# A change to a kernel

A Trainium2 kernel in raw Bass. Each change is traced through the code before it is run; then its result is given, and at the end why.

## The inputs

The reference program's inputs, by name, type and shape:

~~~text
x: float32 [8, 128, 512]
itok_B_3_7: int32 [8]
itok_Bx16_0_63: int32 [8, 16]
itok_B_207_1644: int32 [8]
L0_cond_weight: float32 [8, 512, 512]
L0_attn_wq: float32 [512, 512]
L0_attn_wk: float32 [512, 128]
L0_attn_wv: float32 [512, 128]
L0_attn_wo: float32 [512, 512]
L0_cond2_Wq: float32 [4096, 512]
L0_cond2_Wk: float32 [1024, 512]
L0_cond2_Wv: float32 [1024, 512]
L0_cond2_Wo: float32 [512, 4096]
L0_cond2_q_norm_w: float32 [128]
L0_cond2_k_norm_w: float32 [128]
L0_cond2_k_cache: float32 [64, 32, 8, 128]
L0_cond2_v_cache: float32 [64, 32, 8, 128]
L0_ffn_gate: float32 [8, 16]
L0_ffn_kernel: float32 [512, 512]
L0_ffn_bias: float32 [512]
L0_ffn_lora_A: float32 [16, 32, 512]
L0_ffn_lora_B: float32 [16, 512, 32]
L0_ffn_lora_A_shared: float32 [32, 512]
L0_ffn_lora_B_shared: float32 [512, 32]
~~~

## The kernel

This version passes the check below. Parts that the changes do not touch are left out, as marked.

~~~python
from contextlib import ExitStack
import numpy as np
import concourse.bass as bass
from concourse import mybir
F32 = mybir.dt.float32
R32 = mybir.dt.float32r
BF16 = mybir.dt.bfloat16
I32 = mybir.dt.int32
ALU = mybir.AluOpType
ACT = mybir.ActivationFunctionType
AX = mybir.AxisListType
P = 128
B = 8
D = 512
C = D // P
H1, KV1, HD1 = 32, 8, 16
R1 = H1 // KV1
QKV1 = (H1 + 2 * KV1) * HD1
SCALE1 = HD1 ** -0.5
STEPS = B * KV1
H2, KV2, HD2 = 32, 8, 128
R2 = H2 // KV2
PAGES, PAGE, PAGES_ROW = 64, 32, 16
CACHED = PAGE * PAGES_ROW
KEYS = CACHED + P
KC = KEYS // P
SCALE2 = 1.0 / float(np.sqrt(HD2))
EPS = 1e-6
QC = R2 * HD2
WC = QC + 2 * HD2
GROUPS = KV2 * B
HALF = HD2 // 2
N_LORA, RANK = 16, 32
GJ = 8
LFLAT = D * RANK // GJ
MASKED = -1e30
LOWEST = -3e38
MAGIC_ROUND = 12582912.0
TWO_PI_PARTS = (6.28125, 0.0019350051879882812, 3.019916050561733e-07)
PI_SAFE = 3.1415925
RSQRT_MAGIC = 0x5F3759DF
def build_program(nc, I, out):
    ctx = ExitStack()
    with ctx:
        def sb(name, shape, dt=F32, scope=ctx):
            return scope.enter_context(nc.sbuf_tensor(name, shape, dt))
        def sem(name):
            return ctx.enter_context(nc.semaphore(name))
        x1_dram = nc.dram_tensor("x1_dram", [B, P, D], F32, kind="Internal").ap()
        tabs_dram = nc.dram_tensor("tabs_dram", [B, P, 4 * HD2], F32, kind="Internal").ap()
        aeff_dram = nc.dram_tensor("aeff_dram", [GJ, B, LFLAT], F32, kind="Internal").ap()
        beff_dram = nc.dram_tensor("beff_dram", [GJ, B, LFLAT], F32, kind="Internal").ap()
        bank = [ctx.enter_context(nc.psum_tensor(f"bank{i}", [P, 512], F32)) for i in range(4, 8)]
        pair = [ctx.enter_context(nc.psum_tensor(f"pair{i}", [P, 2, 512], F32)) for i in range(2)]
        b0, b1, b2, b3 = (pair[0][:, 0, :], pair[0][:, 1, :], pair[1][:, 0, :], pair[1][:, 1, :])
        b4, b5, b6, b7 = (t[:, :] for t in bank)
        xT_h = sb("xT_h", [P, C, B * P], R32)
        xT_l = sb("xT_l", [P, C, B * P], R32)
# ... lines 59 to 67 left out
        lw_raw = s1("lw_raw", [P, C, D])
        lw_h, lw_l = s1("lw_h", [P, C, D], R32), s1("lw_l", [P, C, D], R32)
        wa_h, wa_l = s1("wa_h", [P, C, QKV1], R32), s1("wa_l", [P, C, QKV1], R32)
        wo_h, wo_l = s1("wo_h", [P, C, D], R32), s1("wo_l", [P, C, D], R32)
        xr = [s1(f"xr{k}", [P, C, P]) for k in range(2)]
# ... lines 73 to 78 left out
        causal = s1("causal", [P, P])
        ids = s1("ids", [1, B], I32)
        lens_i = s1("lens_i", [P, B], I32)
        pos = s1("pos", [P, B])
        tok_no = s1("tok_no", [P, 1])
        inv_freq = s1("inv_freq", [P, HALF])
        qw, kw = s1("qw", [P, HD2]), s1("kw", [P, HD2])
        gate_bd = s1("gate_bd", [P, GJ * B])
        acc_flat = acc2[:, :, :].rearrange("p b d -> p (b d)")
        AN = B * HALF
# ... lines 89 to 91 left out
        LH = LFLAT // 2
        la = kv[0][:, :, :].rearrange("p c n -> p (c n)")
        leff = kv[1][0:GJ * B, :, :].rearrange("p c n -> p (c n)")
        raw = ExitStack()
        w_raw, wo_raw = sb("w_raw", [P, C, QKV1], F32, raw), sb("wo_raw", [P, C, D], F32, raw)
        raw.close()
        qT = [s1(f"qT{k}", [P, H1 // 2, P], R32) for k in range(2)]
        kT = [s1(f"kT{k}", [P, KV1 // 2, P], R32) for k in range(2)]
# ... lines 100 to 156 left out
        def ev(name):
            if name not in sems:
                sems[name] = sem(name)
            return sems[name]
        counted = {}
        def after(eng, ins, name, n=1):
            counted[name] = counted.get(name, 0) + n
            ins.then_inc(ev(name), n)
            eng.wait_ge(ev(name), counted[name])
        def wait(eng, name, n):
            if n >= 1:
                eng.wait_ge(ev(name), n)
        def f32(ap):
            return ap.bitcast(F32)
        def split_mm(pe, o, pairs, part=0, parts=1):
            size = len(pairs) // parts
            for n in range(size * part, size * (part + 1)):
                ah, al, bh, bl = pairs[n]
                pe.matmul(o, ah, bh, start=(n == 0), stop=False)
                pe.matmul(o, ah, bl, start=False, stop=False)
                last = pe.matmul(o, al, bh, start=False, stop=(n == len(pairs) - 1))
            return last
        def st_constants(who, e):
            if who == "sp":
                e.dma_start(ids[:, :], I["lora_ids"]).then_inc(ev("ld_ids"), 16)
                e.dma_start(page_ids[:, :], I["page_ids"]).then_inc(ev("ld_pages"), 16)
                e.dma_start(lens_i[:, :], I["lens"].partition_broadcast(P)).then_inc(ev("ld_small"), 16)
                e.dma_start(inv_freq[:, :], I["inv_freq"].partition_broadcast(P)).then_inc(ev("ld_small"), 16)
                e.dma_start(qw[:, :], I["q_norm_w"].partition_broadcast(P)).then_inc(ev("ld_small"), 16)
                e.dma_start(kw[:, :], I["k_norm_w"].partition_broadcast(P)).then_inc(ev("ld_small"), 16)
            if who == "pool":
                after(e, e.memset(ident[:, :], 0.0), "po_setup")
                after(e, e.affine_select(out=ident[:, :], in_=ident[:, :], compare_op=ALU.not_equal,
                                         fill=1.0, base=0, pattern=[[-1, P]], channel_multiplier=1), "po_setup")
                e.tensor_copy(ident_r[:, :], ident[:, :]).then_inc(ev("po_ident"), 1)
                after(e, e.memset(causal[:, :], 0.0), "po_setup")
                e.affine_select(out=causal[:, :], in_=causal[:, :], compare_op=ALU.is_ge, fill=MASKED,
                                base=0, pattern=[[-1, P]], channel_multiplier=1).then_inc(ev("po_causal"), 1)
                e.iota(key_no, pattern=[[1, CACHED]], base=0, channel_multiplier=0,
                       allow_small_or_imprecise_dtypes=True).then_inc(ev("po_iota"), 1)
                e.iota(tok_no[:, :], pattern=[[0, 1]], base=0, channel_multiplier=1,
                       allow_small_or_imprecise_dtypes=True).then_inc(ev("po_iota"), 1)
                e.memset(gate_bd[:, :], 0.0).then_inc(ev("po_gate0"), 1)
                e.memset(key_mask[:, :, CACHED:], 0.0).then_inc(ev("po_mask0"), 1)
        def st_lora_eff(who, e, which):
            src, dst = ((I["lora_a"], aeff_dram), (I["lora_b"], beff_dram))[which // 2]
            half = which % 2
            if who == "sp":
                if which == 0:
                    wait(e, "po_gate0", 1)
                    for j in range(GJ):
                        e.dma_start(gate_bd[N_LORA * j:N_LORA * (j + 1), B * j:B * (j + 1)],
                                    I["gate_t"]).then_inc(ev("ld_gate"), 16)
                wait(e, "pe_leff", 2 * which)
                e.dma_start(la, src[:, LH * half:LH * (half + 1)]).then_inc(ev("ld_la"), 16)
                wait(e, "dv_leff", 2 * (which + 1))
                e.dma_start(dst.rearrange("j b n -> (j b) n")[:, LH * half:LH * (half + 1)], leff)\
                    .then_inc(ev("st_leff"), 16)
            if who == "pe":
                if which == 0:
                    wait(e, "ld_gate", 16 * GJ)
                wait(e, "ld_la", 16 * (which + 1))
                for k in range(2):
                    wait(e, "dv_leff", 2 * which + k - 1)
                    e.matmul((b4, b5)[k][0:GJ * B, :], gate_bd[:, :], la[:, 512 * k:512 * (k + 1)],
                             start=True, stop=True).then_inc(ev("pe_leff"), 1)
            if who == "dve":
                wait(e, "st_leff", 16 * which)
                for k in range(2):
                    wait(e, "pe_leff", 2 * which + k + 1)
                    e.tensor_copy(leff[:, 512 * k:512 * (k + 1)], (b4, b5)[k][0:GJ * B, :]).then_inc(ev("dv_leff"), 1)
        def st_masks(who, e):
            if who == "dve":
                link = lambda ins: after(e, ins, "dv_tab")
                wait(e, "ld_small", 64)
                wait(e, "po_iota", 2)
                link(e.tensor_copy(lens[:, :], lens_i[:, :]))
                link(e.tensor_scalar(out=pos[:, :], in0=lens[:, :], scalar1=tok_no[:, 0:1], scalar2=None, op0=ALU.add))
                wait(e, "po_mask0", 1)
                for b in range(B):
                    e.tensor_scalar(out=key_mask[:, b, 0:CACHED], in0=key_no, scalar1=lens[:, b:b + 1],
                                    scalar2=MASKED, op0=ALU.is_ge, op1=ALU.mult).then_inc(ev("dv_mask"), 1)
        def st_angles(who, e):
# ... lines 240 to 255 left out
        def st_table(who, e, n):
            w, t = ((qw, 0), (qw, 1), (kw, 0), (kw, 1))[n]
            if who == "dve":
# ... lines 259 to 267 left out
                wait(e, "st_tab", 16 * n)
                for half in range(2):
                    f = cos if t == 0 else (ang, sin)[half]
                    part = half if t == 0 else 1 - half
                    e.tensor_tensor(tab[:, :, HALF * half:HALF * (half + 1)], f,
                                    w[:, HALF * part:HALF * (part + 1)].unsqueeze(1).broadcast_to([P, B, HALF]),
                                    ALU.mult).then_inc(ev("dv_tabn"), 1)
            if who == "sp":
                wait(e, "dv_tabn", 2 * (n + 1))
                e.dma_start(tabs_dram[:, :, HD2 * n:HD2 * (n + 1)].rearrange("b p d -> p b d"),
                            tab).then_inc(ev("st_tab"), 16)
        def st_weights1(who, e, kind):
            raw, hi, lo = ((w_raw, wa_h, wa_l), (wo_raw, wo_h, wo_l))[kind]
            if who == "sp":
                e.dma_start(raw[:, :, :], I[("w_qkv1", "w_o1")[kind]]).then_inc(ev("ld_w1"), 16)
            if who == "dve":
                wait(e, "ld_w1", 32)
                after(e, e.tensor_copy(hi[:, :, :], raw[:, :, :]), "dv_w1h")
                e.tensor_tensor(lo[:, :, :], raw[:, :, :], f32(hi[:, :, :]), ALU.subtract).then_inc(ev("dv_w1"), 1)
        turn_bank = {"p0": b6, "p1": b7, "0": b0, "1": b1, "2": b2}
        bank_uses = {}
        def turn_place(key):
            if key[0] == "pt":
                return f"p{key[1] % 2}"
            return "0" if key[0] == "o" else "2" if key[0] == "tq" and key[2] in (1, 3) else "1"
        def turn(key):
            where = turn_place(key)
            order = bank_uses.setdefault(where, [])
            if key not in order:
                order.append(key)
            return where, order.index(key)
        def turn_claim(pe, key):
            where, n = turn(key)
            wait(pe, f"turn_free_{where}", n)
            return turn_bank[where]
        def filled(e, key):
            if key in bank_uses.get(turn_place(key), ()):
                where, n = turn(key)
                wait(e, f"turn_ready_{where}", n + 1)
        def emptied(e, key):
            if key in bank_uses.get(turn_place(key), ()):
                where, n = turn(key)
                wait(e, f"turn_free_{where}", n + 1)
        def turn_ready(ins, key):
            ins.then_inc(ev(f"turn_ready_{turn(key)[0]}"), 1)
        def turn_read(e, key):
            filled(e, key)
            return turn_bank[turn(key)[0]]
        def turn_done(ins, key):
            ins.then_inc(ev(f"turn_free_{turn(key)[0]}"), 1)
        def evac_split(who, e, key, dst_h, dst_l, name):
            if who == "act":
                t = turn_read(e, key)
                e.activation(dst_h, t, ACT.Copy).then_inc(ev(f"ac_{name}"), 1)
            if who == "dve":
                t = turn_read(e, key)
                counted[name] = counted.get(name, 0) + 1
                wait(e, f"ac_{name}", counted[name])
                ins = e.tensor_tensor(dst_l, t, f32(dst_h), ALU.subtract)
                turn_done(ins, key)
        def flat(ap):
            return ap.rearrange("p a b -> p (a b)")
        def st_load1(who, e, b):
            if who == "sp":
                if b == 0:
                    wait(e, "ld_ids", 16)
                    st_load1.regs = [e.alloc_register(f"lora_id{k}") for k in range(B)]
                    e.load(st_load1.regs, ids[0:1, :])
                wait(e, "po_lw", b)
                w = e.snap(st_load1.regs[b], min_val=0, max_val=7)
                e.dma_start(lw_raw[:, :, :], I["lora_w"][bass.ds(w, 1), :, :, :].rearrange("a p c n -> (a p) c n"))\
                    .then_inc(ev("ld_lw"), 16)
                wait(e, "po_x", b - 1)
                e.dma_start(xr[b % 2][:, :, :], I["x_t"][:, :, P * b:P * (b + 1)]).then_inc(ev(f"ld_xr{b % 2}"), 16)
        def st_loadx(who, e, b):
            if who == "sp":
                wait(e, "dv_x1", b - 1)
                e.dma_start(x_in[b % 2][:, :], I["x"][b, :, :]).then_inc(ev(f"ld_x{b % 2}"), 16)
        def st_split1(who, e, b):
            cols = slice(P * b, P * (b + 1))
            if who == "dve":
                wait(e, "ld_lw", 16 * (b + 1))
                wait(e, "pe_cond", b)
                e.tensor_copy(lw_h[:, :, :], lw_raw[:, :, :]).then_inc(ev("dv_lw"), 1)
                wait(e, f"ld_xr{b % 2}", 16 * (b // 2 + 1))
                e.tensor_copy(xT_h[:, :, cols], xr[b % 2][:, :, :]).then_inc(ev("dv_x"), 1)
            if who == "pool":
                wait(e, "dv_lw", b + 1)
                wait(e, "pe_cond", b)
                e.tensor_tensor(lw_l[:, :, :], lw_raw[:, :, :], f32(lw_h[:, :, :]), ALU.subtract).then_inc(ev("po_lw"), 1)
                wait(e, "dv_x", b + 1)
                e.tensor_tensor(xT_l[:, :, cols], xr[b % 2][:, :, :], f32(xT_h[:, :, cols]), ALU.subtract).then_inc(ev("po_x"), 1)
        def st_cond(who, e, b, part):
            cols = slice(P * b, P * (b + 1))
            if who == "pe":
                wait(e, "po_lw", b + 1)
                wait(e, "po_x", b + 1)
                wait(e, "dv_x1", b - 2)
                last = split_mm(e, b0, [(xT_h[:, c, cols], xT_l[:, c, cols], lw_h[:, c, :], lw_l[:, c, :])
                                        for c in range(C)], part, 2)
                if part == 1:
                    last.then_inc(ev("pe_cond"), 1)
            if who == "act" and part == 1:
                wait(e, "pe_cond", b + 1)
                filled(e, ("h", b - 1))
                e.activation(h_sb[:, :], b0, ACT.Copy).then_inc(ev("ac_h"), 1)
        def st_hT(who, e, b):
            if who == "pe":
                wait(e, "ac_h", b + 1)
                t = turn_claim(e, ("h", b))
                for c in range(C):
                    last = e.transpose(t[:, P * c:P * (c + 1)], h_sb[:, P * c:P * (c + 1)], ident[:, :])
                turn_ready(last, ("h", b))
            else:
                if who in ("act", "dve"):
                    wait(e, "pe_qkv", 2 * b)
                evac_split(who, e, ("h", b), flat(hT_h[:, :, :]), flat(hT_l[:, :, :]), "hT")
        def st_q1(who, e, b, part):
            q = b1.rearrange("p (h o d) -> p h o d", h=H1, o=1)
            if who == "pe":
                emptied(e, ("h", b))
                if b == 0:
# ... lines 390 to 399 left out
            if who == "dve" and part == 1:
                wait(e, "ac_qs", b + 1)
                e.tensor_tensor(qs[:, :, 2:4, :], q.broadcast_to([P, H1, 2, HD1]), f32(qs[:, :, 0:2, :]),
                                ALU.subtract).then_inc(ev("dv_qs"), 1)
        def st_kv1(who, e, b):
            k = b2[:, 0:KV1 * HD1].rearrange("p (h o d) -> p h o d", h=KV1, o=1)
# ... lines 406 to 416 left out
            if who == "dve":
                wait(e, "ac_vs", b + 1)
                wait(e, "ac_ks", b + 1)
                e.tensor_tensor(ks[:, :, 1::2, :], k.broadcast_to([P, KV1, 2, HD1]), f32(ks[:, :, 0::2, :]),
                                ALU.subtract).then_inc(ev("dv_ks"), 1)
                e.tensor_tensor(vs[b % 2][:, :, 1, :], v, f32(vs[b % 2][:, :, 0, :]), ALU.subtract).then_inc(ev("dv_vs"), 1)
        def st_tq(who, e, b, k):
            key = ("tq", b, k)
            src = flat(ks[:, :, :, :].rearrange("p h f d -> p h (f d)")) if k == 4 else \
                flat(qs[:, :, :, :].rearrange("p h f d -> p h (f d)"))[:, 512 * k:512 * (k + 1)]
            if who == "pe":
# ... lines 428 to 434 left out
                for j in range(4):
                    last = e.transpose(t[:, P * j:P * (j + 1)], src[:, P * j:P * (j + 1)], ident_r[:, :])
                turn_ready(last, key)
            if who == ("act", "dve")[k % 2]:
                dst = kT[b % 2][:, :, :] if k == 4 else qT[b % 2][:, 4 * k:4 * (k + 1), :]
                t = turn_read(e, key)
                wait(e, "pe_s1", 8 * (b - 1))
                if b == 0:
                    wait(e, "dv_w1", 2)
                ins = e.activation(flat(dst), t, ACT.Copy) if who == "act" else e.tensor_copy(flat(dst), t)
                turn_done(ins, key)
        def st_scores1(who, e, b, s):
            n = 8 * b + s
            half, pr = s % 2, s // 2
            rows = slice(64 * half, 64 * (half + 1))
            sc = (b4, b5)[n % 2]
            if who == "pe":
                if s == 0:
                    for k in range(5):
                        emptied(e, ("tq", b, k))
                if n == 0:
                    wait(e, "dv_leff", 8)
                wait(e, "dv_s1", 4 * (n - 1))
                for r in range(R1):
                    last = e.matmul(sc[:, P * r:P * (r + 1)], qT[b % 2][rows, 4 * pr + r, :],
                                    kT[b % 2][rows, pr, :], start=True, stop=True)
                last.then_inc(ev("pe_s1"), 1)
        def st_max1(who, e, b, s):
            n = 8 * b + s
            sc = (b4, b5)[n % 2]
            if who == "dve":
                wait(e, "pe_s1", n + 1)
                filled(e, ("pt", n - 2))
                if n == 0:
# ... lines 469 to 474 left out
        def st_exp1(who, e, b, s):
            n = 8 * b + s
            if who == "act":
                wait(e, "dv_s1", 4 * (n + 1))
                wait(e, "dv_inv1", b - 1)
                for r in range(R1):
                    e.activation(p1[n % 2][:, r, :], p1[n % 2][:, r, :], ACT.Exp, bias=nm1[n % 2][:, r:r + 1],
                                 scale=-1.0, accum_out=sum1[b % 2][:, R1 * s + r:R1 * s + r + 1])\
                        .then_inc(ev("ac_exp1"), 1)
        def st_pt1(who, e, b, s):
            n = 8 * b + s
            key = ("pt", n)
            if who == "pe":
                wait(e, "ac_exp1", 4 * (n + 1))
                t = turn_claim(e, key)
                for r in range(R1):
                    last = e.transpose(t[:, P * r:P * (r + 1)], p1[n % 2][:, r, :], ident[:, :])
                turn_ready(last, key)
        def st_pt1_evac(who, e, b, s):
            n = 8 * b + s
            key = ("pt", n)
            if who in ("act", "dve"):
                wait(e, "pe_pv1", n - 1)
                evac_split(who, e, key, flat(pt_h[n % 2][:, :, :]), flat(pt_l[n % 2][:, :, :]), "pt1")
        def st_pv1(who, e, b, s):
            n = 8 * b + s
            if who == "pe":
# ... lines 502 to 508 left out
                for r in range(R1):
                    o = (b3, b2)[s // 4][:, 2 * HD1 * (R1 * (s % 4) + r):][:, 0:2 * HD1]
                    v = vs[b % 2][:, s, :, :].rearrange("p a d -> p (a d)")
                    e.matmul(o, pt_h[n % 2][:, r, :], v, start=True, stop=False)
                    last = e.matmul(o, pt_l[n % 2][:, r, :], v, start=False, stop=True)
                last.then_inc(ev("pe_pv1"), 1)
        def st_osum(who, e, b, half):
            if who == "dve":
                wait(e, "pe_pv1", 8 * b + 4 * (half + 1))
                if half == 0:
                    wait(e, "dv_onorm", b)
                e.tensor_reduce(osum[:, 16 * half:16 * (half + 1), :],
                                (b3, b2)[half].rearrange("p (h a d) -> p h d a", h=16, a=2), AX.X, ALU.add)\
                    .then_inc(ev("dv_osum"), 1)
        def st_onorm(who, e, b):
            if who == "dve":
                wait(e, "ac_exp1", 32 * (b + 1))
                e.reciprocal(inv1[:, :], sum1[b % 2][:, :]).then_inc(ev("dv_inv1"), 1)
                wait(e, "dv_inv1", b + 1)
                wait(e, "dv_osum", 2 * (b + 1))
                filled(e, ("o", b - 1))
                e.tensor_tensor(o_sb[:, :].rearrange("p (h d) -> p h d", h=H1), osum[:, :, :],
                                inv1[:, :].unsqueeze(2).broadcast_to([P, H1, HD1]), ALU.mult)\
                    .then_inc(ev("dv_onorm"), 1)
        def st_oT(who, e, b):
            key = ("o", b)
            if who == "pe":
                wait(e, "dv_onorm", b + 1)
                wait(e, "ac_h", min(b + 3, B))
                t = turn_claim(e, key)
                for c in range(C):
                    last = e.transpose(t[:, P * c:P * (c + 1)], o_sb[:, P * c:P * (c + 1)], ident[:, :])
                turn_ready(last, key)
            else:
                if who in ("act", "dve"):
                    wait(e, "pe_wo1", b)
                evac_split(who, e, key, flat(oT_h[:, :, :]), flat(oT_l[:, :, :]), "oT")
        def st_wo1(who, e, b, part):
            if who == "pe":
                emptied(e, ("o", b))
                last = split_mm(e, b0, [(oT_h[:, c, :], oT_l[:, c, :], wo_h[:, c, :], wo_l[:, c, :])
                                        for c in range(C)], part, 2)
                if part == 1:
                    last.then_inc(ev("pe_wo1"), 1)
            if who == "dve" and part == 1:
# ... lines 554 to 556 left out
                wait(e, f"st_x1_{b % 2}", 16 * (b // 2))
                e.tensor_tensor(x1[b % 2][:, :], b0, x_in[b % 2][:, :], ALU.add).then_inc(ev("dv_x1"), 1)
            if who == "sp" and part == 1:
                wait(e, "dv_x1", b + 1)
                e.dma_start(x1_dram[b, :, :], x1[b % 2][:, :]).then_inc(ev(f"st_x1_{b % 2}"), 16)
        def st_x1T(who, e, b):
            key = ("x1", b)
            cols = slice(P * b, P * (b + 1))
            if who == "pe":
                wait(e, "dv_x1", b + 1)
# ... lines 567 to 570 left out
            elif who in ("act", "dve"):
                t = turn_read(e, key).rearrange("p (c t) -> p c t", c=C)
                if who == "act":
                    wait(e, "pe_cond", b + 1)
                    e.activation(xT_h[:, :, cols], t, ACT.Copy).then_inc(ev("ac_x1T"), 1)
                else:
                    wait(e, "ac_x1T", b + 1)
                    turn_done(e.tensor_tensor(xT_l[:, :, cols], t, f32(xT_h[:, :, cols]), ALU.subtract), key)
        def st_phase2(who, e):
            for order in bank_uses.values():
                emptied(e, order[-1])
            wait(e, "st_x1_0", 16 * (B // 2))
            wait(e, "st_x1_1", 16 * (B // 2))
        def st_load2(who, e, i):
            if who == "sp":
                g, b = divmod(i, B)
                if i == 0:
                    wait(e, "ld_pages", 16)
                    wait(e, "st_tab", 64)
                    wait(e, "st_leff", 64)
                    wait(e, "pe_qkv", 2 * B)
                    st_load2.regs = [e.alloc_register(f"page{k}") for k in range(PAGES_ROW)]
# ... lines 593 to 600 left out
                for k in range(PAGES_ROW):
                    page = e.snap(st_load2.regs[k], min_val=0, max_val=PAGES - 1)
                    j, c = k % (P // PAGE), k // (P // PAGE)
                    e.dma_start(kv[i % 2][PAGE * j:PAGE * (j + 1), c, :],
                                I["kv_cache"][g, bass.ds(page, 1), :, :].rearrange("a p n -> (a p) n"))\
                        .then_inc(ev(f"ld_kv{i % 2}"), 16)
        def st_wload(who, e, g, c, kind):
            if who == "sp":
                if g == 0 and c == 0:
                    wait(e, "pe_qkv", 2 * B)
                wait(e, f"po_wg{kind}", C * g + c)
                e.dma_start((wst, wost)[kind][:, :], (I["w_qkv2"], I["w_o2"])[kind][g, :, c, :])\
                    .then_inc(ev(f"ld_wg{kind}"), 16)
        def st_wsplit(who, e, g, c, kind):
            n = C * g + c
            w = g % 2
            raw, hi, lo = ((wst, wg_h[w], wg_l[w]), (wost, wog_h[w], wog_l[w]))[kind]
            if who == "dve":
                wait(e, f"ld_wg{kind}", 16 * (n + 1))
                wait(e, "pe_wo2" if kind else "pe_kv", B * (g - 1))
                e.tensor_copy(hi[:, c, :], raw[:, :]).then_inc(ev(f"dv_wg{kind}"), 1)
            if who == "pool":
                wait(e, f"dv_wg{kind}", n + 1)
                wait(e, "pe_wo2" if kind else "pe_kv", B * (g - 1))
                e.tensor_tensor(lo[:, c, :], raw[:, :], f32(hi[:, c, :]), ALU.subtract).then_inc(ev(f"po_wg{kind}"), 1)
        def st_proj(who, e, i, part):
            g, b = divmod(i, B)
            w = g % 2
            cols = slice(P * b, P * (b + 1))
            if who == "pe":
                if i == 0:
# ... lines 632 to 637 left out
                if part < 2:
                    for c in range(2 * part, 2 * part + 2):
                        e.matmul(b4, xT_h[:, c, cols], wg_h[w][:, c, 0:QC], start=(c == 0), stop=False)
                        e.matmul(b4, xT_h[:, c, cols], wg_l[w][:, c, 0:QC], start=False, stop=False)
                        last = e.matmul(b4, xT_l[:, c, cols], wg_h[w][:, c, 0:QC], start=False, stop=(c == C - 1))
# ... lines 643 to 671 left out
        def st_squares(who, e, i):
            if who == "act":
# ... lines 674 to 681 left out
                wait(e, "pe_pv", KC * (i - 1))
                e.activation(VN_h[i % 2][:, :], b5[:, HD2:2 * HD2], ACT.Copy).then_inc(ev("ac_vn"), 1)
            if who == "dve":
                wait(e, "ac_vn", i + 1)
# ... lines 686 to 720 left out
        def st_k_scale(who, e, i):
            if who == "dve":
                wait(e, "po_rstd", 2 * i + 1)
                wait(e, "po_rope", i + 1)
                e.tensor_scalar(out=qk[:, R2, :, :], in0=qk[:, R2, :, :], scalar1=rstd[:, R2:R2 + 1], scalar2=None,
                                op0=ALU.mult).then_inc(ev("dv_k_scale"), 1)
        def st_tk(who, e, i):
            if who == "pe":
                wait(e, f"ld_kv{i % 2}", 16 * PAGES_ROW * (i // 2 + 1))
                wait(e, "dv_s2", 4 * i)
                for c in range(CACHED // P):
                    last = e.transpose(b0[:, P * c:P * (c + 1)], kv[i % 2][:, c, 0:HD2], ident[:, :])
                last.then_inc(ev("pe_tk"), 1)
        def st_tk_evac(who, e, i):
            if who == "act":
                wait(e, "pe_tk", i + 1)
                wait(e, "pe_s2", 4 * i)
                e.activation(KT_h[:, 0:CACHED], b0, ACT.Copy).then_inc(ev("ac_kt"), 1)
            if who == "dve":
                wait(e, "ac_kt", i + 1)
                e.tensor_tensor(KT_l[:, 0:CACHED], b0, f32(KT_h[:, 0:CACHED]), ALU.subtract).then_inc(ev("dv_kt"), 1)
        def st_tq2(who, e, i):
            if who == "pe":
                wait(e, "dv_s2", 4 * i)
                wait(e, "po_rope", i + 1)
                for h in range(R2):
                    last = e.transpose(b1[:, P * h:P * (h + 1)], qk[:, h, :, :].rearrange("p a d -> p (a d)"),
                                       ident[:, :])
                last.then_inc(ev("pe_tq"), 1)
        def st_tq2_evac(who, e, i):
            if who == "act":
                wait(e, "pe_s2", 4 * i)
                wait(e, "pe_tq", i + 1)
                e.activation(QT_h[:, :], b1, ACT.Copy).then_inc(ev("ac_qt"), 1)
            if who == "dve":
                wait(e, "ac_qt", i + 1)
                e.tensor_tensor(QT_l[:, :], b1, f32(QT_h[:, :]), ALU.subtract).then_inc(ev("dv_qt"), 1)
        def st_tkn(who, e, i):
            if who == "pe":
                wait(e, "dv_q_rope", 2 * (i + 1))
                wait(e, "ac_sq", 5 * (i + 1))
                wait(e, "dv_k_scale", i + 1)
                e.transpose(b4[:, 0:P], qk[:, R2, :, :].rearrange("p a d -> p (a d)"), ident[:, :])\
                    .then_inc(ev("pe_tkn"), 1)
        def st_tkn_evac(who, e, i):
            if who == "act":
                wait(e, "pe_tkn", i + 1)
                wait(e, "pe_s2", 4 * i)
                e.activation(KT_h[:, CACHED:], b4[:, 0:P], ACT.Copy).then_inc(ev("ac_ktn"), 1)
            if who == "dve":
                wait(e, "ac_ktn", i + 1)
                e.tensor_tensor(KT_l[:, CACHED:], b4[:, 0:P], f32(KT_h[:, CACHED:]), ALU.subtract)\
                    .then_inc(ev("dv_ktn"), 1)
        def st_v(who, e, i):
            if who == "dve":
                wait(e, f"ld_kv{i % 2}", 16 * PAGES_ROW * (i // 2 + 1))
                wait(e, "pe_pv", KC * i - 1)
                e.tensor_copy(V_h[:, :, :], kv[i % 2][:, :, HD2:]).then_inc(ev("dv_vh"), 1)
            if who == "pool":
                wait(e, "dv_vh", i + 1)
                e.tensor_tensor(V_l[:, :, :], kv[i % 2][:, :, HD2:], f32(V_h[:, :, :]), ALU.subtract)\
                    .then_inc(ev("po_vl"), 1)
# ... lines 783 to 819 left out
        def st_norm2(who, e, i, h):
            n = 4 * i + h
            if who == "dve":
                wait(e, "ac_exp2", n + 1)
                wait(e, "po_norm", n - 3)
                e.reciprocal(inv2[:, h:h + 1], sum2[:, h:h + 1]).then_inc(ev("dv_inv2"), 1)
            if who == "pool":
                wait(e, "dv_inv2", n + 1)
                e.tensor_tensor(prob[:, h, :], prob[:, h, :], inv2[:, h:h + 1].broadcast_to([P, KEYS]), ALU.mult)\
                    .then_inc(ev("po_norm"), 1)
        def st_pt(who, e, i, c):
            n = KC * i + c
            t = (b6, b7, b2)[n % 3]
            if who == "pe":
                wait(e, "po_norm", 4 * (i + 1))
                wait(e, "dv_s2", 4 * (i + 1))
                wait(e, "dv_pt", n - 2)
                for h in range(R2):
                    last = e.transpose(t[:, P * h:P * (h + 1)], prob[:, h, P * c:P * (c + 1)], ident[:, :])
                last.then_inc(ev("pe_pt"), 1)
        def st_pt_evac(who, e, i, c):
            n = KC * i + c
            t = (b6, b7, b2)[n % 3]
            if who == "act":
                wait(e, "pe_pt", n + 1)
                wait(e, "pe_pv", n - 2)
                e.activation(PT_h[n % 3][:, :], t, ACT.Copy).then_inc(ev("ac_pt"), 1)
            if who == "dve":
                wait(e, "ac_pt", n + 1)
                e.tensor_tensor(PT_l[n % 3][:, :], t, f32(PT_h[n % 3][:, :]), ALU.subtract).then_inc(ev("dv_pt"), 1)
        def st_pv(who, e, i, c):
            n = KC * i + c
            if who == "pe":
# ... lines 853 to 861 left out
                e.matmul(b5, vh, PT_l[k][:, :], start=False, stop=False)
                e.matmul(b5, vl, PT_h[k][:, :], start=False, stop=(c == KC - 1)).then_inc(ev("pe_pv"), 1)
        def st_o(who, e, i, part):
            if who == part == "act":
                wait(e, "pe_pv", KC * (i + 1))
                wait(e, "pe_wo2", i)
                e.activation(OT_h[:, :], b5, ACT.Copy).then_inc(ev("ac_o"), 1)
            if who == part == "dve":
                wait(e, "ac_o", i + 1)
                e.tensor_tensor(OT_l[:, :], b5, f32(OT_h[:, :]), ALU.subtract).then_inc(ev("dv_o"), 1)
        def st_wo2(who, e, i):
            g, b = divmod(i, B)
            if who == "pe":
                wait(e, "dv_o", i + 1)
                wait(e, "dv_s2", min(4 * (i + 2), 4 * GROUPS))
                if b == 0:
                    wait(e, "po_wg1", C * (g + 1))
                split_mm(e, b3, [(OT_h[:, P * h:P * (h + 1)], OT_l[:, P * h:P * (h + 1)],
                                  wog_h[g % 2][:, h, :], wog_l[g % 2][:, h, :]) for h in range(R2)])\
                    .then_inc(ev("pe_wo2"), 1)
        def st_acc(who, e, i):
            g, b = divmod(i, B)
            if who == "dve":
                wait(e, "pe_wo2", i + 1)
                if g == 0:
                    e.tensor_copy(acc2[:, b, :], b3).then_inc(ev("dv_acc"), 1)
                else:
                    wait(e, "dv_acc", i - B + 1)
                    e.tensor_tensor(acc2[:, b, :], b3, acc2[:, b, :], ALU.add).then_inc(ev("dv_acc"), 1)
        def st_ffn_load(who, e):
            if who == "sp":
# ... lines 893 to 895 left out
                wait(e, "po_wg1", C * KV2)
                wait(e, "st_leff", 64)
                for c in range(C):
                    for s in range(2):
                        e.dma_start(a_eff[64 * s:64 * (s + 1), :, c, 0:RANK],
                                    aeff_dram[2 * c + s, :, :].rearrange("b (p r) -> p b r", r=RANK)).then_inc(ev("ld_f"), 16)
                e.dma_start(a_sh[:, :, :], I["a_shared"]).then_inc(ev("ld_f"), 16)
            if who == "dve":
# ... lines 904 to 906 left out
        def st_ffn_kern(who, e, c):
            if who == "sp":
                wait(e, "po_kern", c)
                e.dma_start(kst[:, :], I["ffn_kernel"][:, c, :]).then_inc(ev("ld_kern"), 16)
            if who == "dve":
                wait(e, "ld_kern", 16 * (c + 1))
                e.tensor_copy(kern_h[:, c, :], kst[:, :]).then_inc(ev("dv_kern"), 1)
            if who == "pool":
                wait(e, "dv_kern", c + 1)
                e.tensor_tensor(kern_l[:, c, :], kst[:, :], f32(kern_h[:, c, :]), ALU.subtract).then_inc(ev("po_kern"), 1)
        def st_ffn_a(who, e, n):
            r = slice(2 * n, 2 * n + 2)
            if who == "dve":
                wait(e, "dv_ash", 1)
                e.tensor_copy(a_h[:, r, :, :], a_eff[:, r, :, :]).then_inc(ev("dv_ah"), 1)
            if who == "pool":
                wait(e, "dv_ah", n + 1)
                e.tensor_tensor(a_l[:, r, :, :], a_eff[:, r, :, :], f32(a_h[:, r, :, :]), ALU.subtract).then_inc(ev("po_al"), 1)
        def st_ffn_b(who, e):
            if who == "sp":
                wait(e, "pe_kv", GROUPS)
                wait(e, "st_leff", 64)
                for j in range(GJ):
                    rj = RANK // GJ
                    e.dma_start(b_eff[rj * j:rj * (j + 1), :, :],
                                beff_dram[j, :, :].rearrange("b (r o) -> r b o", o=D)).then_inc(ev("ld_b"), 16)
                for b in range(B):
                    e.dma_start(b_eff[RANK:2 * RANK, b, :], I["b_shared"]).then_inc(ev("ld_b"), 16)
                    e.dma_start(b_eff[2 * RANK:2 * RANK + 1, b, :], I["bias"]).then_inc(ev("ld_b"), 16)
        def st_ones(who, e):
            if who == "pool":
                wait(e, "pe_wo2", GROUPS)
                for k in range(2):
                    e.memset(axT[k][2 * RANK:2 * RANK + 1, :], 1.0).then_inc(ev("po_ones"), 1)
        def st_ffn_T(who, e, b):
            k = b % 2
            t = (b0, b1)[k]
            if who == "sp":
                if b == 0:
                    wait(e, "dv_k_rope", 2 * GROUPS)
# ... lines 947 to 963 left out
            if who == "dve":
                wait(e, "ac_fT", b + 1)
                e.tensor_tensor(flat(oT3_l[k][:, :, :]), t, f32(flat(oT3_h[k][:, :, :])), ALU.subtract).then_inc(ev("dv_fT"), 1)
        def st_ffn_ax(who, e, b):
            k = b % 2
            if who == "pe":
# ... lines 970 to 975 left out
                wait(e, "ac_ax", b - 1)
                split_mm(e, (b4, b5)[k][:, 0:2 * RANK],
                         [(oT3_h[k][:, c, :], oT3_l[k][:, c, :], a_h[:, b, c, :], a_l[:, b, c, :]) for c in range(C)])\
                    .then_inc(ev("pe_ax"), 1)
            if who == "act":
                wait(e, "pe_ax", b + 1)
                wait(e, "pe_axT", b)
                e.activation(ax[:, :], (b4, b5)[k][:, 0:2 * RANK], ACT.Copy).then_inc(ev("ac_ax"), 1)
        def st_ffn_mm(who, e, b):
            k = b % 2
# ... lines 986 to 1011 left out
        def st_ffn_out(who, e, b):
            k = b % 2
            if who == "pe":
                if b == 0:
                    wait(e, "ld_b", 16 * (GJ + 2 * B))
                    wait(e, "po_ones", 2)
                wait(e, "ac_axT", b + 1)
                e.matmul((b2, b3)[k], axT[k][:, :], b_eff[:, b, :], start=False, stop=True).then_inc(ev("pe_out"), 1)
            if who == "dve":
                wait(e, "pe_out", b + 1)
                wait(e, f"ld_x1_{k}", 16 * (b // 2 + 1))
                wait(e, f"st_y{k}", 16 * (b // 2))
                e.tensor_tensor(y[k][:, :], (b2, b3)[k], x1_in[k][:, :], ALU.add).then_inc(ev("dv_y"), 1)
            if who == "sp":
                wait(e, "dv_y", b + 1)
                e.dma_start(out[b, :, :], y[k][:, :]).then_inc(ev(f"st_y{k}"), 16)
        def st_end(who, e):
            if who == "sp":
                for k in range(2):
                    wait(e, f"st_y{k}", 16 * (B // 2))
        plan = []
        ALL = ("sp", "pool", "dve", "act", "pe")
        def add(f, *a, on=ALL):
            plan.append((f, a, on))
        add(st_constants)
        add(st_load1, 0)
        add(st_weights1, 0)
        add(st_weights1, 1)
        add(st_split1, 0)
        add(st_cond, 0, 0)
        add(st_cond, 0, 1)
        add(st_load1, 1)
        add(st_lora_eff, 0)
        add(st_hT, 0)
        add(st_q1, 0, 0)
        add(st_q1, 0, 1)
        add(st_kv1, 0)
        add(st_loadx, 0)
        add(st_lora_eff, 1)
        add(st_lora_eff, 2)
        add(st_lora_eff, 3)
        add(st_split1, 1)
        add(st_load1, 2)
        for k in range(5):
            add(st_tq, 0, k)
        add(st_scores1, 0, 0)
        add(st_max1, 0, 0)
        add(st_cond, 1, 0, on=("pe",))
        add(st_cond, 1, 1, on=("pe",))
        PE, EVAC = ("pe",), ("act", "dve", "sp")
        parts = {
            0: [(st_hT, 1)],
            1: [(st_q1, 1, 0)],
            2: [(st_q1, 1, 1)],
            3: [(st_oT, -1), (st_kv1, 1)],
            4: [(st_wo1, -1, 0), (st_tq, 1, 0), (st_tq, 1, 1)],
            5: [(st_wo1, -1, 1), (st_tq, 1, 2), (st_tq, 1, 3)],
            6: [(st_cond, 2, 0)],
            7: [(st_x1T, -1), (st_cond, 2, 1)],
        }
        for n in range(STEPS + 9):
            b, s = divmod(n, 8)
            def step(f, k):
                if 0 <= k < STEPS:
                    add(f, *divmod(k, 8))
            def row(f, k, *a, on=ALL):
                if 0 <= k < B:
                    add(f, k, *a, on=on)
            step(st_pt1, n - 1)
            step(st_scores1, n + 1)
            for f, r, *a in parts[(n - 1) % 8]:
                row(f, (n - 1) // 8 + r, *a, on=EVAC)
            step(st_exp1, n)
            step(st_max1, n + 1)
            if s == 2:
                row(st_osum, b - 1, 1)
                row(st_onorm, b - 1)
            if s == 6:
                row(st_osum, b, 0)
                row(st_tq, b + 1, 4, on=PE)
            step(st_pt1_evac, n - 1)
            step(st_pv1, n - 2)
            if s == 6:
                row(st_tq, b + 1, 4, on=EVAC)
            for f, r, *a in parts[s]:
                row(f, b + r, *a, on=PE)
            if s == 1:
                row(st_split1, b + 2)
                row(st_loadx, b)
            if s == 2:
                row(st_load1, b + 3)
            if b == B - 1:
                if s < C:
                    add(st_wload, 0, s, 0)
                    add(st_wsplit, 0, s, 0)
                else:
                    add(st_wload, 0, s - C, 1)
                    add(st_wsplit, 0, s - C, 1)
                if s == 7:
                    add(st_load2, 0)
                    for part in range(3):
                        add(st_proj, 0, part)
            if n == 1:
                add(st_masks)
            if n == 3:
                add(st_angles)
            if n in (6, 9, 12, 15):
                add(st_table, n // 3 - 2)
        add(st_phase2)
        split_in = {i: [] for i in range(GROUPS)}
        for g in range(1, KV2):
            for c in range(C):
                split_in[B * (g - 1) + 1 + c].append((g, c, 0))
                split_in[B * (g - 1) + C + 1 + c].append((g, c, 1))
        add(st_load2, 1)
# ... lines 1127 to 1140 left out
        for i in range(GROUPS):
            g, b = divmod(i, B)
            nxt, prev = i + 1 < GROUPS, i > 0
            def if_next(f, *a):
                if nxt:
                    add(f, i + 1, *a)
# ... lines 1147 to 1187 left out
            if n == -1:
                add(st_ffn_load, on=("sp",))
            if n == 0:
                add(st_ffn_load, on=("dve",))
            if 0 <= n + 1 < C:
                add(st_ffn_kern, n + 1, on=("sp",))
            if 0 <= n < C:
                add(st_ffn_kern, n, on=("dve", "pool"))
                add(st_ffn_a, n)
            if n == C:
# ... lines 1198 to 1234 left out
        for f, a, on in plan:
# ... lines 1236 to 1245 left out
        def run(who, e):
            for f, a, on in plan:
                if who in on:
                    f(who, e, *a)
        block = ctx.enter_context(nc.Block())
        @block.sync
        def _(e):
            run("sp", e)
        @block.gpsimd
        def _(e):
            run("pool", e)
        @block.vector
        def _(e):
            run("dve", e)
        @block.scalar
        def _(e):
            run("act", e)
        @block.tensor
        def _(e):
            run("pe", e)
def kernel(**inputs):
# ... lines 1267 to 1272 left out
    def chunks(w):
        return con(w.reshape(-1, P, w.shape[-1]).transpose(1, 0, 2))
# ... lines 1275 to 1307 left out
    I = {k: nc.dram_tensor(f"in_{k}", v.shape, mybir.dt.from_np(v.dtype), kind="ExternalInput").ap()
         for k, v in arrays.items()}
    out = nc.dram_tensor("out_y", (B, P, D), mybir.dt.float32, kind="ExternalOutput").ap()
# ... lines 1311 to 1314 left out
~~~

## The check

Each version is built for the chip and then run in the instruction-level simulator with its race detector on. The run must end, and the outputs must be finite and agree with the reference within bounds. A version can fail by a data race, a semaphore race, a deadlock, NaN or inf, wrong values, a read of memory that it has not written, or a refusal by the build. The simulator fills memory that was never written with NaN and refuses most reads of bytes that still belong to an earlier tile. The race detector takes semaphore waits and drains, with what follows from them, as order. Queue order serves between TensorE's matmuls and transposes, except in the row-tile case below; on another engine it does not order a compute instruction's write after an earlier compute instruction's read, whatever the distance. It also counts as data races, when nothing orders them, two engines on one PSUM bank and 32-partition quadrant, reads included; two matmuls from different row tiles of one tiling mode into one bank and quadrant; and two Pool instructions in which different Q7 cores both read or both write the same 16 partitions, the cores being counted from each operand's start partition. A wait on an engine's compute instruction covers its earlier compute instructions. Most reads of SBUF or PSUM bytes last written under another tensor's name are refused, padding included.

## Change 1, to the kernel above

~~~diff
--- before.py
+++ after.py
@@ -178,7 +178,6 @@
             return last
         def st_constants(who, e):
             if who == "sp":
-                e.dma_start(ids[:, :], I["lora_ids"]).then_inc(ev("ld_ids"), 16)
                 e.dma_start(page_ids[:, :], I["page_ids"]).then_inc(ev("ld_pages"), 16)
                 e.dma_start(lens_i[:, :], I["lens"].partition_broadcast(P)).then_inc(ev("ld_small"), 16)
                 e.dma_start(inv_freq[:, :], I["inv_freq"].partition_broadcast(P)).then_inc(ev("ld_small"), 16)
@@ -198,9 +197,7 @@
                        allow_small_or_imprecise_dtypes=True).then_inc(ev("po_iota"), 1)
                 e.memset(gate_bd[:, :], 0.0).then_inc(ev("po_gate0"), 1)
                 e.memset(key_mask[:, :, CACHED:], 0.0).then_inc(ev("po_mask0"), 1)
-        def st_lora_eff(who, e, which):
-            src, dst = ((I["lora_a"], aeff_dram), (I["lora_b"], beff_dram))[which // 2]
-            half = which % 2
+        def st_lora_load(who, e, which):
             if who == "sp":
                 if which == 0:
                     wait(e, "po_gate0", 1)
@@ -208,23 +205,28 @@
                         e.dma_start(gate_bd[N_LORA * j:N_LORA * (j + 1), B * j:B * (j + 1)],
                                     I["gate_t"]).then_inc(ev("ld_gate"), 16)
                 wait(e, "pe_leff", 2 * which)
+                src, half = I[("lora_a", "lora_b")[which // 2]], which % 2
                 e.dma_start(la, src[:, LH * half:LH * (half + 1)]).then_inc(ev("ld_la"), 16)
+        def st_lora_eff(who, e, m, rows_h):
+            which, k = divmod(m, 2)
+            if who == "pe":
+                wait(e, "ac_h", rows_h)
+                if m == 0:
+                    wait(e, "ld_gate", 16 * GJ)
+                wait(e, "ld_la", 16 * (which + 1))
+                wait(e, "dv_leff", m)
+                e.matmul(b0[0:GJ * B, :], gate_bd[:, :], la[:, 512 * k:512 * (k + 1)],
+                         start=True, stop=True).then_inc(ev("pe_leff"), 1)
+            if who == "dve":
+                wait(e, "st_leff", 16 * which)
+                wait(e, "pe_leff", m + 1)
+                e.tensor_copy(leff[:, 512 * k:512 * (k + 1)], b0[0:GJ * B, :]).then_inc(ev("dv_leff"), 1)
+        def st_lora_store(who, e, which):
+            if who == "sp":
+                dst, half = (aeff_dram, beff_dram)[which // 2], which % 2
                 wait(e, "dv_leff", 2 * (which + 1))
                 e.dma_start(dst.rearrange("j b n -> (j b) n")[:, LH * half:LH * (half + 1)], leff)\
                     .then_inc(ev("st_leff"), 16)
-            if who == "pe":
-                if which == 0:
-                    wait(e, "ld_gate", 16 * GJ)
-                wait(e, "ld_la", 16 * (which + 1))
-                for k in range(2):
-                    wait(e, "dv_leff", 2 * which + k - 1)
-                    e.matmul((b4, b5)[k][0:GJ * B, :], gate_bd[:, :], la[:, 512 * k:512 * (k + 1)],
-                             start=True, stop=True).then_inc(ev("pe_leff"), 1)
-            if who == "dve":
-                wait(e, "st_leff", 16 * which)
-                for k in range(2):
-                    wait(e, "pe_leff", 2 * which + k + 1)
-                    e.tensor_copy(leff[:, 512 * k:512 * (k + 1)], (b4, b5)[k][0:GJ * B, :]).then_inc(ev("dv_leff"), 1)
         def st_masks(who, e):
             if who == "dve":
                 link = lambda ins: after(e, ins, "dv_tab")
@@ -279,9 +281,9 @@
         def st_weights1(who, e, kind):
             raw, hi, lo = ((w_raw, wa_h, wa_l), (wo_raw, wo_h, wo_l))[kind]
             if who == "sp":
-                e.dma_start(raw[:, :, :], I[("w_qkv1", "w_o1")[kind]]).then_inc(ev("ld_w1"), 16)
-            if who == "dve":
-                wait(e, "ld_w1", 32)
+                e.dma_start(raw[:, :, :], I[("w_qkv1", "w_o1")[kind]]).then_inc(ev(f"ld_w1_{kind}"), 16)
+            if who == "dve":
+                wait(e, f"ld_w1_{kind}", 16)
                 after(e, e.tensor_copy(hi[:, :, :], raw[:, :, :]), "dv_w1h")
                 e.tensor_tensor(lo[:, :, :], raw[:, :, :], f32(hi[:, :, :]), ALU.subtract).then_inc(ev("dv_w1"), 1)
         turn_bank = {"p0": b6, "p1": b7, "0": b0, "1": b1, "2": b2}
@@ -330,14 +332,15 @@
         def st_load1(who, e, b):
             if who == "sp":
                 if b == 0:
+                    e.dma_start(ids[:, :], I["lora_ids"]).then_inc(ev("ld_ids"), 16)
                     wait(e, "ld_ids", 16)
                     st_load1.regs = [e.alloc_register(f"lora_id{k}") for k in range(B)]
                     e.load(st_load1.regs, ids[0:1, :])
-                wait(e, "po_lw", b)
+                wait(e, "lw_split", b)
                 w = e.snap(st_load1.regs[b], min_val=0, max_val=7)
                 e.dma_start(lw_raw[:, :, :], I["lora_w"][bass.ds(w, 1), :, :, :].rearrange("a p c n -> (a p) c n"))\
                     .then_inc(ev("ld_lw"), 16)
-                wait(e, "po_x", b - 1)
+                wait(e, "x_split", b - 1)
                 e.dma_start(xr[b % 2][:, :, :], I["x_t"][:, :, P * b:P * (b + 1)]).then_inc(ev(f"ld_xr{b % 2}"), 16)
         def st_loadx(who, e, b):
             if who == "sp":
@@ -351,18 +354,20 @@
                 e.tensor_copy(lw_h[:, :, :], lw_raw[:, :, :]).then_inc(ev("dv_lw"), 1)
                 wait(e, f"ld_xr{b % 2}", 16 * (b // 2 + 1))
                 e.tensor_copy(xT_h[:, :, cols], xr[b % 2][:, :, :]).then_inc(ev("dv_x"), 1)
-            if who == "pool":
+            if who == ("pool" if b else "dve"):
                 wait(e, "dv_lw", b + 1)
                 wait(e, "pe_cond", b)
-                e.tensor_tensor(lw_l[:, :, :], lw_raw[:, :, :], f32(lw_h[:, :, :]), ALU.subtract).then_inc(ev("po_lw"), 1)
+                e.tensor_tensor(lw_l[:, :, :], lw_raw[:, :, :], f32(lw_h[:, :, :]), ALU.subtract).then_inc(ev("lw_split"), 1)
                 wait(e, "dv_x", b + 1)
-                e.tensor_tensor(xT_l[:, :, cols], xr[b % 2][:, :, :], f32(xT_h[:, :, cols]), ALU.subtract).then_inc(ev("po_x"), 1)
+                e.tensor_tensor(xT_l[:, :, cols], xr[b % 2][:, :, :], f32(xT_h[:, :, cols]), ALU.subtract).then_inc(ev("x_split"), 1)
         def st_cond(who, e, b, part):
             cols = slice(P * b, P * (b + 1))
             if who == "pe":
-                wait(e, "po_lw", b + 1)
-                wait(e, "po_x", b + 1)
+                wait(e, "lw_split", b + 1)
+                wait(e, "x_split", b + 1)
                 wait(e, "dv_x1", b - 2)
+                if b == 2:
+                    wait(e, "dv_leff", 4)
                 last = split_mm(e, b0, [(xT_h[:, c, cols], xT_l[:, c, cols], lw_h[:, c, :], lw_l[:, c, :])
                                         for c in range(C)], part, 2)
                 if part == 1:
@@ -374,6 +379,8 @@
         def st_hT(who, e, b):
             if who == "pe":
                 wait(e, "ac_h", b + 1)
+                if b == 0:
+                    wait(e, "po_ident", 1)
                 t = turn_claim(e, ("h", b))
                 for c in range(C):
                     last = e.transpose(t[:, P * c:P * (c + 1)], h_sb[:, P * c:P * (c + 1)], ident[:, :])
@@ -452,8 +459,6 @@
                 if s == 0:
                     for k in range(5):
                         emptied(e, ("tq", b, k))
-                if n == 0:
-                    wait(e, "dv_leff", 8)
                 wait(e, "dv_s1", 4 * (n - 1))
                 for r in range(R1):
                     last = e.matmul(sc[:, P * r:P * (r + 1)], qT[b % 2][rows, 4 * pr + r, :],
@@ -535,6 +540,8 @@
             if who == "pe":
                 wait(e, "dv_onorm", b + 1)
                 wait(e, "ac_h", min(b + 3, B))
+                if b < 2:
+                    wait(e, "dv_leff", 6 + 2 * b)
                 t = turn_claim(e, key)
                 for c in range(C):
                     last = e.transpose(t[:, P * c:P * (c + 1)], o_sb[:, P * c:P * (c + 1)], ident[:, :])
@@ -1033,27 +1040,25 @@
         ALL = ("sp", "pool", "dve", "act", "pe")
         def add(f, *a, on=ALL):
             plan.append((f, a, on))
+        add(st_load1, 0)
         add(st_constants)
-        add(st_load1, 0)
-        add(st_weights1, 0)
-        add(st_weights1, 1)
+        add(st_weights1, 0, on=("sp",))
+        add(st_weights1, 1, on=("sp",))
         add(st_split1, 0)
+        add(st_load1, 1)
+        add(st_weights1, 0, on=("dve",))
         add(st_cond, 0, 0)
         add(st_cond, 0, 1)
-        add(st_load1, 1)
-        add(st_lora_eff, 0)
         add(st_hT, 0)
         add(st_q1, 0, 0)
         add(st_q1, 0, 1)
         add(st_kv1, 0)
-        add(st_loadx, 0)
-        add(st_lora_eff, 1)
-        add(st_lora_eff, 2)
-        add(st_lora_eff, 3)
         add(st_split1, 1)
-        add(st_load1, 2)
         for k in range(5):
             add(st_tq, 0, k)
+        add(st_weights1, 1, on=("dve",))
+        add(st_load1, 2)
+        add(st_lora_load, 0)
         add(st_scores1, 0, 0)
         add(st_max1, 0, 0)
         add(st_cond, 1, 0, on=("pe",))
@@ -1069,6 +1074,7 @@
             6: [(st_cond, 2, 0)],
             7: [(st_x1T, -1), (st_cond, 2, 1)],
         }
+        lora_ticks = (1, 2, 4, 5, 9, 10, 17, 18)
         for n in range(STEPS + 9):
             b, s = divmod(n, 8)
             def step(f, k):
@@ -1081,6 +1087,8 @@
             step(st_scores1, n + 1)
             for f, r, *a in parts[(n - 1) % 8]:
                 row(f, (n - 1) // 8 + r, *a, on=EVAC)
+            if n - 1 in lora_ticks:
+                add(st_lora_eff, lora_ticks.index(n - 1), 0, on=("dve",))
             step(st_exp1, n)
             step(st_max1, n + 1)
             if s == 2:
@@ -1111,6 +1119,13 @@
                     add(st_load2, 0)
                     for part in range(3):
                         add(st_proj, 0, part)
+            if n in lora_ticks:
+                add(st_lora_eff, lora_ticks.index(n), b + 2, on=PE)
+            if n in (3, 6, 11, 19):
+                which = (3, 6, 11, 19).index(n)
+                add(st_lora_store, which)
+                if which < 3:
+                    add(st_lora_load, which + 1)
             if n == 1:
                 add(st_masks)
             if n == 3:
~~~

### Trace

1. The hunks, in order.
 - `st_constants`: the `ids` load leaves SP's constants.
 - `st_lora_eff` becomes three functions: `st_lora_load` (SP, `gate_bd`, `la`), `st_lora_eff(m, rows_h)` (PE/DVE, now in `b0` instead of `b4`/`b5`), and `st_lora_store` (SP, `leff` to DRAM).
 - `st_weights1`: semaphore `ld_w1` becomes `ld_w1_0` and `ld_w1_1`.
 - `st_load1`: `ids` load added; waits renamed to `lw_split`, `x_split`.
 - `st_split1`: row 0's low halves move from Pool to DVE.
 - `st_cond`: renamed waits, plus `dv_leff` 4 for row 2.
 - `st_hT`: adds `po_ident` for row 0.
 - `st_scores1`: loses the `dv_leff` 8 wait.
 - `st_oT`: adds `dv_leff` 6 and 8 for rows 0 and 1.
 - Plan prologue: reordered; `st_weights1` is split into SP and DVE entries; `st_loadx(0)` is dropped.
 - Loop: `lora_ticks`, with stores at n = 3, 6, 11, 19 and loads at n = 3, 6, 11.

2. `ids`. SP issues the DMA with `ld_ids` += 16, then `wait(e, "ld_ids", 16)`, then `e.load(...)`. The full 16 means that the data landed, which closes the read of `ids`.

3. `ld_w1_{kind}`. Each semaphore gets one DMA of 16, and DVE waits for 16 on each. With two DMAs on separate semaphores, no partial completions can mix. The Trainium skill, on why a DMA increments its semaphore by 16, asks for one semaphore per in-flight transfer, and this keeps to it.

4. `st_split1(0)` on DVE. `dv_lw` goes to 1, `dv_x` to 1, then `wait dv_lw 1`, the subtract into `lw_l` (`lw_split` 1), `wait dv_x 1`, and the subtract into `xT_l` (`x_split` 1). All operands are in SBUF, legal on DVE. For rows 1 and up Pool increments `lw_split`. Could Pool's row 1 increment come before DVE's? Pool waits `pe_cond` 1, and PE's `st_cond(0)` waits `lw_split` 1 and `x_split` 1. The increments are ordered.

5. `b0` sharing, by ticks on PE. Before the loop come `st_cond(0)` and `st_cond(1)`.
 - n = 1, 2 (b = 0): m = 0, 1 with `rows_h` 2, so `ac_h` >= 2 means row 1 has been copied out. m = 1 waits `dv_leff` 1.
 - n = 4, 5: m = 2, 3. `st_cond(2, 0)` at n = 6 waits `dv_leff` 4.
 - n = 9, 10: m = 4, 5 with `ac_h` 3. `st_oT(0)` at n = 11 waits `dv_leff` 6.
 - n = 14: `st_cond(3)` waits `dv_x1` 1, so row 0's `st_wo1` result has been read.
 - n = 17, 18: m = 6, 7 with `ac_h` 4. `st_oT(1)` at n = 19 waits `dv_leff` 8.
 No reader of `b0` is left uncovered. The PSUM rule of one engine at a time per bank and quadrant is met by these waits.

6. Does ACT's copy of row 1 come in time for m = 0? `parts[7]` under EVAC at n = 0 gives `st_cond(1, 1)` on ACT, ahead of PE's wait at n = 1. For `ac_h` 3 it is n = 8 against PE at n = 9. Neither forms a cycle.

7. The removed `dv_leff` 8 wait at n = 0. It kept `b4`/`b5` free of LoRA matmuls; none is there any more. Closed by `e.matmul(b0[0:GJ * B, :], ...)`.

8. SP's loads and stores. `st_lora_load(1)` waits `pe_leff` 2 at n = 3, after m = 1 was issued at n = 2. The store waits `dv_leff` 2, and DVE's m = 1 copy is placed at n = 3. DVE's m = 2 waits `st_leff` 16 at n = 5. `la` and `leff` are each reused behind a wait.

9. `st_loadx(0)`. The loop's `row(st_loadx, b)` at n = 1 still loads row 0. The exact `ld_x` wait in `st_wo1` is left out, so nothing is concluded from it.

10. The weight splits. DVE's order in the new prologue is: `st_split1(0)`; `st_weights1(0)`; its parts of `st_hT(0)`, `st_q1(0, 1)`, `st_kv1(0)`; `st_split1(1)`; `st_tq(0, 0..4)`; and only then `st_weights1(1)`. Who waits on `dv_w1`? `st_tq` has, for both evacuating engines,
 `if b == 0: wait(e, "dv_w1", 2)`.
 It guards `qT`/`kT`, which are allocated after `raw.close()` over the bytes of `w_raw` and `wo_raw`.

11. Which engine runs that wait? `if who == ("act", "dve")[k % 2]`: k = 0, 2, 4 is ACT and k = 1, 3 is DVE. The printed increments of `dv_w1` are those of `st_weights1`'s `e.tensor_tensor(lo...)`, on DVE: kind 0 brings it to 1 and kind 1 to 2. At `st_tq(0, 1)` DVE therefore waits for 2 with the value at 1.

12. Can the second increment arrive some other way? `add(st_weights1, 1, on=("dve",))` stands after the loop `for k in range(5): add(st_tq, 0, k)`, and `run` emits each engine's instructions in plan order. The increment lies behind the wait in DVE's own stream. A DVE wait holds everything after it, so the value stays at 1. In the old order both `st_weights1` entries came before `st_tq`, and the wait was already met.

13. The rest follows. ACT stops at `st_tq(0, 0)` on the same wait, so bank `b1` is not released by `turn_done`. PE's `st_scores1(0, 0)` waits at `emptied(e, ("tq", 0, k))`. SP and Pool stall later on DVE semaphores.

14. Could something fail before it? `st_q1` and `st_kv1` are partly left out; an unseen `dv_w1` wait there could only stop the run sooner. Printed accesses to the aliased bytes under `qT`/`kT` wait for `dv_w1` 2, so they do not race with the late read of `wo_raw`. `st_hT(0)` has `po_ident` 1, set by Pool from `st_constants`, which waits for nobody outside Pool.

15. Weighing. The `b0` interleaving, the semaphore renames and the row 0 split hold. The self-wait of DVE at `st_tq(0, 1)` on `dv_w1` 2 does not depend on the schedule and comes in the prologue. The forecast is a deadlock, with DVE waiting for an increment that its own later instruction would make.

Verdict before the run: it deadlocks (chance of passing: 3 in 100).

### Result

The version deadlocked.

~~~text
DeadlockException: Deadlock detected!
simulate(): machine quiescent with 23 timeline(s) still parked — deadlock:
  Core 0: DVE waits for an instruction of its own.
  Core 0: DVE is stuck at I-12544 (TensorCopy, kernel.py:451): dv_w1 (Sem175) is 1 and must be >= 2. 
~~~

## Trying a fix

Steps 11 and 12 found it: DVE's own wait on `dv_w1` >= 2 in `st_tq(0, 1)` sits at 1. The repair must issue kind 1's split before `st_tq`. Lowering the wait instead would leave the reuse of `wo_raw`'s bytes unguarded.

~~~diff
--- before.py
+++ after.py
@@ -1055,7 +1055,7 @@
         add(st_kv1, 0)
         add(st_split1, 1)
+        add(st_weights1, 1, on=("dve",))
         for k in range(5):
             add(st_tq, 0, k)
-        add(st_weights1, 1, on=("dve",))
         add(st_load1, 2)
         add(st_lora_load, 0)
~~~

DVE now raises `dv_w1` to 2 before its first evacuation in `st_tq`. That split waits only for `ld_w1_1`, whose load SP issues early, and for its own `dv_w1h`, so no cycle arises. The split still follows all of row 0's earlier work. The remaining risk is a fault hidden behind the deadlock, in the `b0` turns of the LoRA matmuls or in left-out lines; the printed waits there appear sound. Chance of passing: 87 in 100.

The patched version passed the check.

The pass confirms that the late split was the deadlock's cause and that this order passes the check; the patched version was not run on a chip. The patch cures the fault and leaves the wait for 2 whole. It gives up one part of the change: in DVE's stream the split of `wo_raw` now precedes DVE's row 0 `st_tq` evacuations instead of following them. ACT's row 0 evacuations wait for that split in either order. The `b0` turns passed only together with the rest.

## Why change 1 failed

The deciding rule comes from the code and the message: an engine cannot pass a wait whose increment it issues later itself. In the kernel before the change, both `st_weights1` entries preceded every `st_tq` in the plan, so DVE had issued both increments before it came to the wait.

The Trainium skill lists unsatisfiable semaphore waits as a cause of hangs (Debugging Trainium Hangs) and describes VectorE's queue as strict FIFO (PSUM — Partial Sum Buffer), so a chip should hang too (inferred, not run).

The trace in hindsight. The trace's forecast was right, by the real cause; steps 10 to 12 decided it, and they hold. Step 13's "waits at `emptied`" is doubtful: tq 0 and tq 2 share `b1`, so PE likely stops earlier, claiming it for tq 2; that claim is among left-out lines. Its last sentence is wrong for SP: SP stops in `st_load1(3)` on `lw_split` 3, which Pool raises; Pool in turn waits for DVE's `dv_lw` 3. The pass of the patched version, which keeps the change's other lines, settles step 9's doubt over row 0's `x_in` load and supports step 5's `b0` interleaving, for the checker only.

To carry over. When a stage is moved later on one engine, list every wait on that stage's semaphore, including waits the same engine makes. An increment that the engine's own wait needs, and that the engine itself makes, must precede the wait in its stream. For a wait on another engine, check that the increment does not in turn depend on something behind that wait.
